# A change to a kernel

A Trainium2 kernel in Tile for eight cores. Each change is traced through the code before it is run; then its result is given, and at the end why.

## The inputs

From the reference program:

~~~python
kernel_name = 'mk_adaln_d1_jaxref_r8_9622e4'
~~~

The reference program's inputs, by name, type and shape, before any split over the cores:

~~~text
L0_attn_input: bfloat16 [8, 512, 128]
L0_attn_qkv: bfloat16 [128, 3, 16, 64]
L0_attn_q_bias: bfloat16 [16, 64]
L0_attn_positional: bfloat16 [32, 16, 64]
L0_attn_out_kernel: bfloat16 [1024, 128]
L0_attn_out_bias: bfloat16 [128]
L0_ffn_Wg: bfloat16 [128, 16]
L0_ffn_bg: bfloat16 [16]
L0_ffn_W1: bfloat16 [16, 128, 512]
L0_ffn_b1: bfloat16 [16, 512]
L0_ffn_W2: bfloat16 [16, 512, 128]
L0_ffn_b2: bfloat16 [16, 128]
L0_c: bfloat16 [8, 128]
L0_wmod: bfloat16 [128, 768]
~~~

## The kernel

This version passes the check below. Lines that stand in the diff are not repeated here, as marked.

~~~python
import numpy as np
import ml_dtypes
import concourse.bass as bass
import concourse.tile as tile
from concourse import mybir
BF = mybir.dt.bfloat16
F16 = mybir.dt.float16
F32 = mybir.dt.float32
I32 = mybir.dt.int32
ALU = mybir.AluOpType
AF = mybir.ActivationFunctionType
AX = mybir.AxisListType
S, D, NH, HS, NF = 512, 128, 16, 64, 32
NE, HID, CAP = 16, 512, 256
NT = 4
SLOT = 32
NOV = 15
NSLOT = 1024
QS = float((3.0 * D * HS * NH) ** -0.25)
OS = float((NH * HS * D) ** -0.25)
KAPPA = float(np.sqrt(2.0) * NF ** -0.5 * HS ** -0.5)
MAGIC = 12582912.0
OFF = [0, 512, 896, 1152]
UNITS = [[0], [1], [2, 3]]
def input_shard_spec():
    b = ("core_a", "core_b", "hbm")
    return {"L0_attn_input": (b, None, None), "L0_c": (b, None)}
def _tables():
    pos = np.arange(S, dtype=np.float64)[:, None]
    idx = np.arange(NF)[None, :]
    ang = pos * 1250 ** (-(idx // 2 * 2) / NF)
    sn, cs = np.sin(ang).T, np.cos(ang).T
    even = (np.arange(NF) % 2 == 0)[:, None]
    key = np.where(even, sn, cs)
    t1 = np.where(even, -cs, cs) * (KAPPA * QS)
    t2 = sn * (KAPPA * QS)
    one = np.ones((64, S))
    ta = np.concatenate([one, t1, t2])
    tb = np.concatenate([t1, t2, one])
    swap = np.zeros((128, 32))
    swap[np.arange(32), np.arange(32) ^ 1] = 1
    small = np.concatenate([np.eye(128), swap, np.triu(np.ones((128, 128)), 1)], axis=1)
    bf = ml_dtypes.bfloat16
    return small.astype(bf), np.concatenate([ta, tb], axis=1).astype(bf), np.concatenate([key, key]).astype(bf)
def kernel(tc, ins, outs):
    nc = tc.nc
    V, A, G, T, SY = nc.vector, nc.scalar, nc.gpsimd, nc.tensor, nc.sync
    out = outs[0]
    pid = V.partition_id()
    tabs = _tables()
    smalld = nc.inline_tensor(tabs[0], name="tsmall")
    rotd = nc.inline_tensor(tabs[1], name="trot")
    keyd = nc.inline_tensor(tabs[2], name="tkey")
    with (
        tc.tile_pool(name="sb", bufs=1) as sb,
        tc.tile_pool(name="wk", bufs=2) as wk,
        tc.tile_pool(name="ps", bufs=1, space=bass.MemoryType.PSUM) as ps,
    ):
        def pS():
            return ps.tile([128, 2, 512], F32, name="pS", tag="S", bufs=2)
        def pO(shape=(128, 512), dt=F32):
            return ps.tile(list(shape), dt, name="pO", tag="O", bufs=2)
        def pT(dt=F32, n=512):
            return ps.tile([128, n], dt, name="pT", tag="T", bufs=2)
        def tl(shape, dt, name):
            return sb.tile(shape, dt, name=name)
        warm = tl([128, 512], BF, "warm")
        V.memset(warm[:], 1.0)
        ones = warm[:, 0:128]
# ... lines 70 to 76 stand in the diff
        SY.dma_start(out=tab[:], in_=smalld[:, :])
        wmod = tl([128, 768], BF, "wmod")
        A.dma_start(out=wmod[:], in_=ins["L0_wmod"][:, :])
        qkv = tl([128, 3, 1024], BF, "qkv")
        def ldqkv(i):
            SY.dma_start(out=qkv[:, i, :], in_=ins["L0_attn_qkv"][:, i].rearrange("d n h -> d (n h)"))
        ldqkv(0)
        posn = tl([32, 1024], BF, "posn")
        A.dma_start(out=posn[:], in_=ins["L0_attn_positional"][:, :, :].rearrange("f n h -> f (n h)"))
        qbr = tl([8, 128], BF, "qbr")
        A.dma_start(out=qbr[:], in_=ins["L0_attn_q_bias"][:, :].rearrange("(g a) h -> g (a h)", a=2))
        ldqkv(1)
        rot = tl([128, 2, 512], BF, "rot")
        SY.dma_start(out=rot[:].rearrange("p a b -> p (a b)"), in_=rotd[:, :])
        NK = 3
        KA = [tl([128, 512], BF, f"KA{s}") for s in range(NK)]
        KB = [tl([128, 512], BF, f"KB{s}") for s in range(NK)]
        for s in range(NK):
            SY.dma_start(out=KA[s][64:128, :], in_=keyd[:, :])
# ... lines 96 to 101 stand in the diff
        SY.dma_start(out=wo[:], in_=ins["L0_attn_out_kernel"][:, :].rearrange("(g p) d -> p g d", p=128))
        wg = tl([128, NE], BF, "wg")
# ... lines 104 to 111 stand in the diff
        w2 = tl([128, NE, 4, D], BF, "w2")
        def ldw(i):
            e0 = (i % 4) * 4
            if i < 4:
                SY.dma_start(out=w1[:, e0:e0 + 4, :], in_=ins["L0_ffn_W1"][e0:e0 + 4].rearrange("e d h -> d e h"))
            else:
                SY.dma_start(out=w2[:, e0:e0 + 4].rearrange("p e a b -> p e (a b)"), in_=ins["L0_ffn_W2"][e0:e0 + 4].rearrange("e (p c) d -> p e (c d)", c=4))
        ident = tab[:, 0:128]
        swap = tab[:, 128:160]
        triS = tab[:, 160:288]
        V1 = tl([128, NT, NH, 65], BF, "V1")
# ... lines 123 to 176 stand in the diff
        modc = tl([128, 6], F32, "modc")
        V.tensor_copy(modc[:], pm[:, 0:6])
# ... lines 179 to 189 stand in the diff
            T.transpose(ptp[:, g * 64 + 32:g * 64 + 64], posn[:, g * 128:(g + 1) * 128], swap[0:32, :])
# ... lines 191 to 196 stand in the diff
        for g in range(8):
# ... lines 198 to 212 stand in the diff
        def proj_v(t, hf, eng):
            pv_ = pT()
            T.matmul(pv_[:], lhsT=hT[:, t * 128:(t + 1) * 128], rhs=qkv[:, 2, hf * 512:(hf + 1) * 512], start=True, stop=True)
            eng(V1[:, t, hf * 8:(hf + 1) * 8, 0:64], pv_[:].rearrange("p (n h) -> p n h", h=64))
        def proj_q1(g, ab):
            pq = pT()
            T.matmul(pq[:], lhsT=WQ[:, g, ab, :], rhs=hT[:], start=True, stop=True)
            q = wk.tile([128, S], BF, name=f"Q{ab}", tag=f"Q{ab}", bufs=2)
            V.scalar_tensor_tensor(q[:], pq[:], bc[:, ab, g:g + 1], rot[:, ab, :], op0=ALU.add, op1=ALU.mult)
            return q
        def proj_k(g, direct):
            s = g % NK
            pk = pT()
            T.matmul(pk[:], lhsT=qkv[:, 1, g * 128:(g + 1) * 128], rhs=hT[:], start=True, stop=True)
            if direct:
                A.mul(KA[s][0:64, :], pk[0:64, :], KSC)
                V.tensor_scalar(KB[s][64:128, :], pk[64:128, :], KSC, None, op0=ALU.mult)
            else:
                k2 = wk.tile([128, S], BF, name="k2", tag="k2", bufs=2)
                A.mul(k2[:], pk[:], KSC)
                SY.dma_start(out=KA[s][0:64, :], in_=k2[0:64, :])
                SY.dma_start(out=KB[s][64:128, :], in_=k2[64:128, :])
        oT = tl([128, 8, S], BF, "oT")
        rinv = tl([128, 8, NT, 2], F32, "rinv")
        def newPT():
            return wk.tile([128, 2, 1280], BF, name="PT", tag="PT", bufs=2)
        def score_unit(g, Q, PT, u, negm=None):
            K = (KA[g % NK], KB[g % NK])
            sp = pS()
            n = 0
            for j in u:
                w = S - 128 * j
                for ab in range(2):
                    T.matmul(sp[:, ab, n:n + w], lhsT=K[ab][:, j * 128:(j + 1) * 128], rhs=Q[ab][:, j * 128:S], start=True, stop=negm is None)
                    if negm is not None:
                        T.matmul(sp[:, ab, n:n + w], lhsT=ident[0:2, ab:ab + 1].to_broadcast([2, 128]), rhs=negm[:, j * 128:S], start=False, stop=True)
                n += w
            o0 = OFF[u[0]]
            A.activation(PT[:, :, o0:o0 + n], sp[:, :, 0:n], AF.Exp)
            for j in u:
                blk = PT[:, :, OFF[j]:OFF[j] + 128]
                G.affine_select(blk, blk, pattern=[[0, 2], [1, 128]], compare_op=ALU.is_ge, fill=0.0, base=0, channel_multiplier=-1)
        def newON():
            return wk.tile([128, NT, 128], BF, name="oN", tag="oN", bufs=2)
        def pv_half(g, PT, oN, b):
            o = pO((128, 2, 2, 65))
            for ii in range(2):
                i = 2 * b + ii
                for ab in range(2):
                    for j in range(i + 1):
                        c0 = OFF[j] + (i - j) * 128
                        T.matmul(o[:, ii, ab, :], lhsT=PT[:, ab, c0:c0 + 128], rhs=V1[:, j, 2 * g + ab, :], start=(j == 0), stop=(j == i))
            ri = rinv[:, g, 2 * b:2 * b + 2, :]
            V.reciprocal(ri, o[:, :, :, 64])
            dst = oN[:, 2 * b:2 * b + 2, :].rearrange("p i (a h) -> p i a h", a=2)
            V.tensor_tensor(dst, o[:, :, :, 0:64], ri.unsqueeze(3).to_broadcast([128, 2, 2, 64]), op=ALU.mult)
        def transp(g, oN, engs):
            pt = pT(BF, 512)
            n = len(engs)
            for h in range(n):
# ... lines 273 to 280 stand in the diff
                T.matmul(pg[:, i * 128:(i + 1) * 128], lhsT=sil[:].to_broadcast([128, 128]), rhs=wmod[:, k * 128:(k + 1) * 128], start=True, stop=True)
            A.copy(graw[:], pg[:, 0:256])
        graw = tl([128, 256], F32, "graw")
        gsg = tl([128, 256], F32, "gsg")
        gmag = tl([128, 256], F32, "gmag")
        gab = tl([128, 2, 128], F32, "gab")
        wos = tl([128, 8, D], BF, "wos")
        gas = tl([128, D], F32, "gas")
        gob = tl([128, D], F32, "gob")
        gobh = tl([128, D], BF, "gobh")
        gobl = tl([128, D], BF, "gobl")
        iof = tl([128, NSLOT], F16, "iof")
        io16 = tl([128, 16], F32, "io16")
        rev16 = tl([128, 16], F32, "rev16")
# ... lines 295 to 304 stand in the diff
            lambda: G.tensor_tensor(gmag[:], graw[:], gsg[:], op=ALU.mult),
            lambda: G.tensor_scalar(gmag[:], gmag[:], 0.25, None, op0=ALU.max),
            lambda: G.tensor_tensor(gab[:].rearrange("p a b -> p (a b)"), gmag[:], gsg[:], op=ALU.mult),
            lambda: G.tensor_scalar(gas[:], gab[:, 0, :], QS * OS, None, op0=ALU.mult),
            lambda: G.tensor_tensor(wos[:, 0:4], wo[:, 0:4], gas[:].unsqueeze(1).to_broadcast([128, 4, D]), op=ALU.mult),
            lambda: G.tensor_tensor(wos[:, 4:8], wo[:, 4:8], gas[:].unsqueeze(1).to_broadcast([128, 4, D]), op=ALU.mult),
            lambda: G.tensor_tensor(gob[:], gab[:, 0, :], ob[:], op=ALU.mult),
            lambda: G.tensor_copy(gobh[:], gob[:]),
            lambda: G.tensor_tensor(gobl[:], gob[:], gobh[:], op=ALU.subtract),
            lambda: G.tensor_copy(iof[:, 0:512], ioi[:, 0:512]),
            lambda: G.tensor_copy(iof[:, 512:1024], ioi[:, 512:1024]),
            lambda: G.tensor_copy(io16[:], ioi[:, 0:16]),
# ... lines 317 to 327 stand in the diff
            for _ in range(n):
                if gsteps:
                    gsteps.pop(0)()
        proj_k(0, True)
        Qn = [proj_q1(0, 0), proj_q1(0, 1)]
        proj_k(1, False)
        PTs, oNs = {}, {}
        for g in range(8):
            Q = Qn
# ... lines 337 to 380 stand in the diff
            outproj(g)
        pv_half(7, PTs[7], oNs[7], 1)
        for g in range(4, 6):
            outproj(g)
# ... lines 385 to 403 stand in the diff
            negmask = tl([128, 128], BF, "negmask")
            G.memset(negmask[:], 0.0)
            G.affine_select(negmask[:], negmask[:], pattern=[[-1, 128]], compare_op=ALU.is_ge, fill=-1e30, base=0, channel_multiplier=1)
            residual()
            for g in range(8):
                proj_k(g, True)
                Q = [proj_q1(g, 0), proj_q1(g, 1)]
                K = (KA[g % NK], KB[g % NK])
                mx8 = wk.tile([128, NT, 2], BF, name="mx8", tag="mx8", bufs=1)
                for i in range(NT):
                    sp = pS()
                    n = (i + 1) * 128
                    for ab in range(2):
                        T.matmul(sp[:, ab, 0:n], lhsT=Q[ab][:, i * 128:n], rhs=K[ab][:, 0:n], start=True, stop=False)
                        T.matmul(sp[:, ab, i * 128:n], lhsT=ident, rhs=negmask[:], start=False, stop=True)
                    V.tensor_reduce(mx8[:, i, :], sp[:, :, 0:n], axis=AX.X, op=ALU.max)
                pn = pO((128, 512), BF)
                for i in range(NT):
                    T.transpose(pn[0:2, i * 128:(i + 1) * 128], mx8[:, i, :], ident)
                negm = wk.tile([2, S], BF, name="negm", tag="negm", bufs=1)
                V.tensor_scalar(negm[:], pn[0:2, :], -1.0, None, op0=ALU.mult)
                PT = newPT()
                for u in UNITS:
                    score_unit(g, Q, PT, u, negm)
# ... lines 428 to 459 stand in the diff
            T.matmul(pr[:, 0:64].rearrange("p (a b) -> p a b", b=16), lhsT=triS, rhs=oh[:, j, :].unsqueeze(1).to_broadcast([128, NT, 16]), start=(j == 0), stop=False, skip_group_check=True)
        for j in range(NT):
            T.matmul(pr[:, j * 16:64].rearrange("p (a b) -> p a b", b=16), lhsT=ident, rhs=oh[:, j, :].unsqueeze(1).to_broadcast([128, NT - j, 16]), start=False, stop=(j == NT - 1), skip_group_check=True)
        n1 = tl([128, 16], I32, "n1")
        V.tensor_scalar(n1[:], pn_[:, 0:16], 1.0, -1.0, op0=ALU.max, op1=ALU.add)
# ... lines 465 to 552 stand in the diff
                T.matmul(p[:, s * 128:(s + 1) * 128], lhsT=ebc(hf, 4 * s, 4 * s + 4), rhs=b2[:], start=(s == 0), stop=False, skip_group_check=True)
            for s in range(4):
                for hc in range(4):
                    for c in range(4):
                        u = 4 * s + c
                        if hf and u >= NOV:
                            continue
                        w = (wov2 if hf else w2)[:, u, hc, :]
# ... lines 561 to 593 stand in the diff
            cc.remote_dma_broadcast_einops(allx[:].rearrange("p r t d -> p r (t d)"), fin[:].rearrange("p t d -> p (t d)"), remote_sem=recv, repeat="R p f -> S p R f")
            cc.wait_inc(recv, 16, acquire=[allx[:]])
        SY.dma_start(out=out[:, :, :].rearrange("b (p t) d -> p b t d", t=NT), in_=allx[:])
~~~

## The check

Each version is built for the chip and then run in the instruction-level simulator with its race detector on. The run must end, and the outputs must be finite and agree with the reference within bounds. A version can fail by a data race, a semaphore race, a deadlock, NaN or inf, wrong values, a read of memory that it has not written, or a refusal by the build. The simulator fills memory that was never written with NaN and refuses most reads of bytes that still belong to an earlier tile. Tile gives a tile its slot at its first write; tiles of one tag take their slots in the order in which the code first writes them, while other ready work may be reordered; a deadlock over slots is found when the kernel is built.

## Change 1, to the kernel above

~~~diff
--- before.py
+++ after.py
@@ -70,7 +70,7 @@
         scr = tl([128, 1], F32, "scr")
         A.activation(scr[:], warm[:, 0:1], AF.Exp)
         x = tl([128, NT, D], BF, "x")
-        SY.dma_start(out=x[:], in_=ins["L0_attn_input"][0].rearrange("(p t) d -> p t d", t=NT))
+        SY.dma_start(out=x[:], in_=ins["L0_attn_input"][0].rearrange("(t p) d -> p t d", p=128))
         cT = tl([128, 1], BF, "cT")
         A.dma_start(out=cT[:], in_=ins["L0_c"][:, :].rearrange("o d -> d o"))
         tab = tl([128, 288], BF, "tab")
@@ -96,6 +96,8 @@
             SY.dma_start(out=KB[s][0:64, :], in_=keyd[:, :])
             if s == 0:
                 ldqkv(2)
+        xr = tl([128, NT, D], BF, "xr")
+        SY.dma_start(out=xr[:], in_=ins["L0_attn_input"][0].rearrange("(p t) d -> p t d", t=NT))
         ob = tl([128, D], BF, "ob")
         SY.dma_start(out=ob[:], in_=ins["L0_attn_out_bias"][:].unsqueeze(0).to_broadcast([128, D]))
         wo = tl([128, 8, D], BF, "wo")
@@ -104,8 +106,10 @@
         SY.dma_start(out=wg[:], in_=ins["L0_ffn_Wg"][:, :])
         bg = tl([1, NE], BF, "bg")
         SY.dma_start(out=bg[:], in_=ins["L0_ffn_bg"][:].unsqueeze(0))
-        b1 = tl([NE, HID], BF, "b1")
-        SY.dma_start(out=b1[:], in_=ins["L0_ffn_b1"][:, :])
+        b1 = tl([128, HID], BF, "b1")
+        G.memset(b1[:], 0.0)
+        for k in range(4):
+            SY.dma_start(out=b1[32 * k:32 * k + NE, :], in_=ins["L0_ffn_b1"][:, :])
         b2 = tl([NE, D], BF, "b2")
         SY.dma_start(out=b2[:], in_=ins["L0_ffn_b2"][:, :])
         w1 = tl([128, NE, 512], BF, "w1")
@@ -123,54 +127,40 @@
         G.memset(V1[:, :, :, 64:65], 1.0)
         onesf = tl([128, 16], F32, "onesf")
         G.memset(onesf[:], 1.0)
+        half = tl([128, NT], F32, "half")
+        G.memset(half[:], -0.5)
+        fb = tl([1, 1], F32, "fb")
+        G.memset(fb[:], 255.5)
         ioi = tl([128, NSLOT], I32, "ioi")
         G.iota(ioi[:], pattern=[[1, NSLOT]], base=0, channel_multiplier=0)
         pidi = tl([128, 8], I32, "pidi")
         G.iota(pidi[:], pattern=[[128, 8]], base=0, channel_multiplier=1)
-        def layernorm(src, xh, nm):
+        def moments(src, nm):
             st = wk.tile([128, NT, 6], F32, name="st" + nm, tag="lnst")
             mv = wk.tile([128, NT, 2], F32, name="mv" + nm, tag="lnmv")
             for t in range(NT):
                 V.bn_stats(st[:, t, :], src[:, t, :])
             for t in range(NT):
                 V.bn_aggr(mv[:, t, :], st[:, t, :])
+            rs = wk.tile([128, NT], F32, name="rs" + nm, tag="lnrs")
             ve = wk.tile([128, NT], F32, name="ve" + nm, tag="lnve")
-            V.tensor_scalar(ve[:], mv[:, :, 1], 1e-5, None, op0=ALU.add)
-            yi = wk.tile([128, NT], I32, name="yi" + nm, tag="lnyi")
-            V.tensor_scalar(yi[:], ve[:].bitcast(I32), -0.5, 1595932665.0, op0=ALU.mult, op1=ALU.add)
-            y = yi[:].bitcast(F32)
-            for it, (c0, c1) in enumerate(((0.703952253, 0.703952253 * 2.38924456), (0.5, 1.5), (0.5, 1.5))):
-                q = wk.tile([128, NT], F32, name=f"q{it}" + nm, tag=f"lnq{it}")
-                V.tensor_tensor(q[:], y, y, op=ALU.mult)
-                V.scalar_tensor_tensor(q[:], q[:], -c0, ve[:], op0=ALU.mult, op1=ALU.mult)
-                rs = wk.tile([128, NT], F32, name=f"rs{it}" + nm, tag=f"lnrs{it}")
-                V.scalar_tensor_tensor(rs[:], q[:], c1, y, op0=ALU.add, op1=ALU.mult)
-                y = rs[:]
-            for t in range(NT):
-                V.tensor_scalar(xh[:, t, :], src[:, t, :], mv[:, t, 0:1], y[:, t:t + 1], op0=ALU.subtract, op1=ALU.mult)
+            G.tensor_scalar(ve[:], mv[:, :, 1], 1e-5, None, op0=ALU.add)
+            G.tensor_tensor(rs[:], ve[:], half[:], op=ALU.pow)
+            return mv, rs
         ET = mybir.EngineType
         man = tc.manual_schedule(engines={ET.PE, ET.Activation, ET.DVE, ET.Pool})
         man.__enter__()
         pw0 = pS()
-        for _ in range(9):
+        for _ in range(7):
             T.matmul(pw0[:, 0, :], lhsT=ones, rhs=warm[:], start=True, stop=True)
         th = tl([128, 1], F32, "th")
         A.activation(th[:], cT[:], AF.Tanh, scale=0.5)
         xh = tl([128, NT, D], BF, "xh")
-        layernorm(x, xh, "a")
+        mva, rsa = moments(x, "a")
         sl = tl([128, 1], F32, "sl")
         V.tensor_scalar(sl[:], th[:], 1.0, 0.5, op0=ALU.add, op1=ALU.mult)
         sil = tl([128, 1], BF, "sil")
         V.tensor_tensor(sil[:], sl[:], cT[:], op=ALU.mult)
-        WQ = tl([128, 8, 2, 128], BF, "WQ")
-        wqv = qkv[:, 0, :].rearrange("p (g a c) -> p g a c", a=2, c=64)
-        G.tensor_copy(WQ[:, :, 0, 0:64], wqv[:, :, 0, :])
-        G.tensor_copy(WQ[:, :, 1, 64:128], wqv[:, :, 1, :])
-        ptq = pO((128, 1024), BF)
-        for g in range(8):
-            T.transpose(ptq[:, g * 128:(g + 1) * 128], qkv[:, 0, g * 128:(g + 1) * 128], ident)
-        wqT = tl([128, 8, 128], BF, "wqT")
-        A.copy(wqT[:].rearrange("p a b -> p (a b)"), ptq[:])
         pm = pT()
         for k in range(6):
             T.matmul(pm[:, k:k + 1], lhsT=wmod[:, k * 128:(k + 1) * 128], rhs=sil[:], start=True, stop=True)
@@ -179,11 +169,17 @@
         ca1 = tl([128, 2], F32, "ca1")
         V.tensor_scalar(ca1[:, 0:1], modc[:, 1:2], 1.0, None, op0=ALU.add)
         V.tensor_scalar(ca1[:, 1:2], modc[:, 4:5], 1.0, None, op0=ALU.add)
-        ptr = pT(BF, 512)
         for t in range(NT):
-            T.transpose(ptr[:, t * 128:(t + 1) * 128], xh[:, t, :], ident)
-        hT = tl([128, S], BF, "hT")
-        V.tensor_scalar(hT[:].rearrange("p (q t) -> p t q", t=NT), ptr[:].rearrange("p (t q) -> p t q", t=NT), ca1[:, 0:1], modc[:, 0:1], op0=ALU.mult, op1=ALU.add)
+            V.tensor_scalar(xh[:, t, :], x[:, t, :], mva[:, t, 0:1], rsa[:, t:t + 1], op0=ALU.subtract, op1=ALU.mult)
+        WQ = tl([128, 8, 2, 128], BF, "WQ")
+        wqv = qkv[:, 0, :].rearrange("p (g a c) -> p g a c", a=2, c=64)
+        G.tensor_copy(WQ[:, :, 0, 0:64], wqv[:, :, 0, :])
+        G.tensor_copy(WQ[:, :, 1, 64:128], wqv[:, :, 1, :])
+        ptq = pO((128, 1024), BF)
+        wqT = tl([128, 8, 128], BF, "wqT")
+        for g in range(8):
+            T.transpose(ptq[:, g * 128:(g + 1) * 128], qkv[:, 0, g * 128:(g + 1) * 128], ident)
+        A.copy(wqT[:, 0:4, :].rearrange("p a b -> p (a b)"), ptq[:, 0:512])
         ptp = pO((128, 1024), BF)
         for g in range(8):
             T.transpose(ptp[:, g * 64:g * 64 + 32], posn[:, g * 128:(g + 1) * 128], ident[0:32, 0:32])
@@ -191,6 +187,12 @@
         T.transpose(ptp[:, 512:520], qbr[:], ident[0:8, 0:8])
         posT = tl([128, 8, 64], BF, "posT")
         A.copy(posT[:].rearrange("p a b -> p (a b)"), ptp[:, 0:512])
+        ptr = pT(BF, 512)
+        for t in range(NT):
+            T.transpose(ptr[:, t * 128:(t + 1) * 128], xh[:, t, :], ident)
+        V.tensor_copy(wqT[:, 4:8, :].rearrange("p a b -> p (a b)"), ptq[:, 512:1024])
+        hT = tl([128, S], BF, "hT")
+        V.tensor_scalar(hT[:], ptr[:], ca1[:, 0:1], modc[:, 0:1], op0=ALU.mult, op1=ALU.add)
         qbc = tl([128, 8], BF, "qbc")
         V.tensor_copy(qbc[:], ptp[:, 512:520])
         pw = pS()
@@ -198,15 +200,15 @@
             for ab in range(2):
                 r = slice(ab * 64, ab * 64 + 64)
                 T.matmul(pw[:, ab, g * 64:(g + 1) * 64], lhsT=wqT[r, g, :], rhs=posT[r, g, :], start=True, stop=True)
-        pcb = pT()
-        for g in range(8):
-            T.matmul(pcb[64:128, g:g + 1], lhsT=posT[0:64, g, :], rhs=qbc[0:64, g:g + 1], start=True, stop=True)
-            T.matmul(pcb[0:64, 8 + g:9 + g], lhsT=posT[64:128, g, :], rhs=qbc[64:128, g:g + 1], start=True, stop=True)
         A.copy(WQ[:, :, 0, 64:128], pw[:, 0, :].rearrange("p (g c) -> p g c", g=8))
         V.tensor_copy(WQ[:, :, 1, 0:64], pw[:, 1, :].rearrange("p (g c) -> p g c", g=8))
         bc = tl([128, 2, 8], F32, "bc")
         V.tensor_scalar(bc[0:64, 0, :], qbc[0:64, :], 1.0 / QS, None, op0=ALU.mult)
         V.tensor_scalar(bc[64:128, 1, :], qbc[64:128, :], 1.0 / QS, None, op0=ALU.mult)
+        pcb = pO()
+        for g in range(8):
+            T.matmul(pcb[64:128, g:g + 1], lhsT=posT[0:64, g, :], rhs=qbc[0:64, g:g + 1], start=True, stop=True)
+            T.matmul(pcb[0:64, 8 + g:9 + g], lhsT=posT[64:128, g, :], rhs=qbc[64:128, g:g + 1], start=True, stop=True)
         V.tensor_scalar(bc[64:128, 0, :], pcb[64:128, 0:8], 1.0 / QS, None, op0=ALU.mult)
         V.tensor_scalar(bc[0:64, 1, :], pcb[0:64, 8:16], 1.0 / QS, None, op0=ALU.mult)
         KSC = QS * QS / 8.0
@@ -273,8 +275,8 @@
                 i0, i1 = h * NT // n, (h + 1) * NT // n
                 for i in range(i0, i1):
                     T.transpose(pt[:, i * 128:(i + 1) * 128], oN[:, i, :], ident)
-                dst = oT[:, g, :].rearrange("p (t q) -> p q t", t=NT)[:, 32 * i0:32 * i1, :]
-                engs[h](dst, pt[:, i0 * 128:i1 * 128].rearrange("p (q t) -> p q t", t=NT))
+                dst = oT[:, g, i0 * 128:i1 * 128]
+                engs[h](dst, pt[:, i0 * 128:i1 * 128])
         def gates_a():
             pg = pT()
             for i, k in enumerate((2, 5)):
@@ -295,10 +297,14 @@
         e32 = tl([128, 16], F32, "e32")
         e32m = tl([128, 16], F32, "e32m")
         pidf = tl([128, 8], F32, "pidf")
-        E = tl([16, NSLOT], BF, "E")
+        E = tl([128, NSLOT], BF, "E")
         lmask = tl([128, 16], F32, "lmask")
         identh = tl([128, 128], F16, "identh")
         ctx = tl([128, 16], F32, "ctx")
+        sbc = tl([128, 1], BF, "sbc")
+        cvec = tl([128, 16], F32, "cvec")
+        pidm = tl([128, 1], F32, "pidm")
+        pidmi = tl([128, 1], I32, "pidmi")
         gsteps = [
             lambda: G.tensor_scalar(gsg[:], graw[:], 0.0, 2.0, op0=ALU.is_ge, op1=ALU.mult),
             lambda: G.tensor_scalar(gsg[:], gsg[:], -1.0, None, op0=ALU.add),
@@ -317,11 +323,12 @@
             lambda: G.tensor_scalar(rev16[:], io16[:], -1.0, 16.0, op0=ALU.mult, op1=ALU.add),
             lambda: G.tensor_scalar(e32[:], io16[:], 32.0, -1.0, op0=ALU.mult, op1=ALU.add),
             lambda: G.tensor_scalar(e32m[:], io16[:], 32.0, -480.0, op0=ALU.mult, op1=ALU.add),
-            lambda: G.tensor_copy(pidf[:], pidi[:]),
-            lambda: G.tensor_scalar(E[:, 0:512].rearrange("p (a b) -> p a b", b=SLOT), io16[0:16, :].unsqueeze(2).to_broadcast([16, 16, SLOT]), pidf[0:16, 0:1], None, op0=ALU.is_equal),
+            lambda: (G.tensor_copy(pidf[:], pidi[:]), V.tensor_scalar(pidmi[:], pidi[:, 0:1], 31, None, op0=ALU.bitwise_and), G.tensor_copy(pidm[:], pidmi[:])),
+            lambda: G.tensor_scalar(E[:, 0:512].rearrange("p (a b) -> p a b", b=SLOT), io16[:].unsqueeze(2).to_broadcast([128, 16, SLOT]), pidm[:, 0:1], None, op0=ALU.is_equal),
             lambda: G.memset(lmask[:, 0:8], 1.0),
             lambda: G.memset(lmask[:, 8:16], 0.0),
             lambda: G.memset(ctx[:, 0:1], 0.0),
+            lambda: G.tensor_copy(sbc[:], modc[:, 3:4]),
             lambda: G.tensor_copy(identh[:], ident),
         ]
         def gstep(n):
@@ -337,44 +344,45 @@
             Qn = [None, None]
             PTs[g] = newPT()
             score_unit(g, Q, PTs[g], UNITS[0])
-            if g == 0:
-                for t in range(NT):
-                    proj_v(t, 0, V.tensor_copy if t % 2 == 0 else A.copy)
-            if g >= 2:
-                transp(g - 2, oNs[g - 2], [V.tensor_copy if g % 2 == 0 else A.copy])
+            if g < 7:
+                Qn = [proj_q1(g + 1, 0), proj_q1(g + 1, 1)]
             if g >= 1:
                 oNs[g - 1] = newON()
                 pv_half(g - 1, PTs[g - 1], oNs[g - 1], 0)
-            if g < 7:
-                Qn[0] = proj_q1(g + 1, 0)
             score_unit(g, Q, PTs[g], UNITS[1])
+            if g == 0:
+                for t in range(2):
+                    proj_v(t, 0, V.tensor_copy if t % 2 == 0 else A.copy)
             if g >= 1:
                 pv_half(g - 1, PTs[g - 1], oNs[g - 1], 1)
-            if g < 7:
-                Qn[1] = proj_q1(g + 1, 1)
             score_unit(g, Q, PTs[g], UNITS[2])
+            if g == 0:
+                for t in range(2, 4):
+                    proj_v(t, 0, V.tensor_copy if t % 2 == 0 else A.copy)
+            if g >= 2:
+                transp(g - 2, oNs[g - 2], [V.tensor_copy])
             if g < 6:
                 proj_k(g + 2, False)
-            if g == 0:
+            if g == 1:
                 gates_a()
-            if g < 4:
-                proj_v(g, 1, A.copy if g % 2 == 0 else V.tensor_copy)
+            if 0 < g < 5:
+                proj_v(g - 1, 1, A.copy if g % 2 == 0 else V.tensor_copy)
             gstep(4)
             ldw(g)
         py = pT()
         pyf = py[:]
         def residual():
-            T.matmul(pyf, lhsT=ident, rhs=x[:].rearrange("p a b -> p (a b)"), start=True, stop=False, skip_group_check=True)
+            T.matmul(pyf, lhsT=ident, rhs=xr[:].rearrange("p a b -> p (a b)"), start=True, stop=False, skip_group_check=True)
             for gg in (gobh, gobl):
                 T.matmul(pyf.rearrange("p (a b) -> p a b", b=D), lhsT=ones[0:1, :], rhs=gg[0:1, :].unsqueeze(1).to_broadcast([1, NT, D]), start=False, stop=False, skip_group_check=True)
         def outproj(g):
             for t in range(NT):
-                T.matmul(pyf[:, t * 128:(t + 1) * 128], lhsT=oT[:, g, t * 128:(t + 1) * 128], rhs=wos[:, g, :], start=False, stop=(g == 7), skip_group_check=True)
+                T.matmul(pyf[:, t * 128:(t + 1) * 128], lhsT=oT[:, g, :].rearrange("p (q t) -> p t q", t=NT)[:, t, :], rhs=wos[:, g, :], start=False, stop=(g == 7), skip_group_check=True)
         x1 = tl([128, NT, D], F32, "x1")
         xh2 = tl([128, NT, D], BF, "xh2")
         pyv = pyf.rearrange("p (a b) -> p a b", b=D)
         residual()
-        transp(6, oNs[6], [A.copy])
+        transp(6, oNs[6], [V.tensor_copy])
         oNs[7] = newON()
         pv_half(7, PTs[7], oNs[7], 0)
         for g in range(4):
@@ -385,19 +393,34 @@
         transp(7, oNs[7], [A.copy, V.tensor_copy])
         ok1 = tl([128, 64], F32, "ok1")
         rv = rinv[:].rearrange("p a b c -> p (a b c)")
-        V.tensor_scalar(ok1[:], rv, 1e-30, None, op0=ALU.is_ge)
+        G.tensor_scalar(ok1[:], rv, 1e-30, None, op0=ALU.is_ge)
+        ok2 = tl([128, 64], F32, "ok2")
+        G.tensor_scalar(ok2[:], rv, 1e25, None, op0=ALU.is_le)
         ok = tl([128, 64], BF, "ok")
-        V.scalar_tensor_tensor(ok[:], rv, 1e25, ok1[:], op0=ALU.is_le, op1=ALU.mult)
+        G.tensor_tensor(ok[:], ok1[:], ok2[:], op=ALU.mult)
         outproj(6)
+        outproj(7)
         pf = pO()
         T.matmul(pf[0:1, 0:64], lhsT=ones[:, 0:1], rhs=ok[:], start=True, stop=True)
-        outproj(7)
-        okm = tl([1, 1], F32, "okm")
-        V.tensor_reduce(okm[:], pf[0:1, 0:64], axis=AX.X, op=ALU.min)
+        bad64 = tl([1, 64], F32, "bad64")
         bad = tl([1, 1], I32, "bad")
-        V.tensor_scalar(bad[:], okm[:], 127.5, None, op0=ALU.is_lt)
-        layernorm(pyv, xh2, "b")
-        A.copy(x1[:].rearrange("p a b -> p (a b)"), pyf)
+        badf = tl([1, 1], F32, "badf")
+        A.activation(bad64[:], pf[0:1, 0:64], AF.Relu, scale=-2.0, bias=fb[:], accum_out=badf[:])
+        A.copy(bad[:], badf[:])
+        xc = tl([128, NT, D], BF, "xc")
+        nmr = tl([128, NT], F32, "nmr")
+        def ln2():
+            mv, rs = moments(pyv, "b")
+            ng = wk.tile([128, NT], F32, name="ng", tag="ng", bufs=1)
+            V.tensor_scalar(ng[:], mv[:, :, 0], -1.0, None, op0=ALU.mult)
+            for t in range(2):
+                V.tensor_scalar(xc[:, t, :], pyv[:, t, :], ng[:, t:t + 1], None, op0=ALU.add)
+            for t in range(2, 4):
+                A.activation(xc[:, t, :], pyv[:, t, :], AF.Identity, bias=ng[:, t:t + 1])
+            G.tensor_copy(rs2[:], rs[:])
+            G.tensor_tensor(nmr[:], ng[:], rs[:], op=ALU.mult)
+        rs2 = tl([128, NT], F32, "rs2")
+        ln2()
         man.__exit__(None, None, None)
         flag = nc.values_load(bad[0:1, 0:1], min_val=0, max_val=1)
         with tc.If(flag > 0):
@@ -428,32 +451,48 @@
                 oN = newON()
                 pv_half(g, PT, oN, 0)
                 pv_half(g, PT, oN, 1)
-                transp(g, oN, [A.copy])
+                transp(g, oN, [V.tensor_copy])
                 outproj(g)
-            layernorm(pyv, xh2, "b")
-            A.copy(x1[:].rearrange("p a b -> p (a b)"), pyf)
+            ln2()
+        man = tc.manual_schedule(engines={ET.PE, ET.Activation, ET.DVE, ET.Pool, ET.SP})
+        man.__enter__()
+        pcv = pO()
+        T.matmul(pcv[:, 0:16], lhsT=sbc[:].to_broadcast([128, 128]), rhs=wg[:], start=True, stop=False)
+        T.matmul(pcv[:, 0:16], lhsT=ones[0:1, :], rhs=bg[:], start=False, stop=True)
+        A.copy(cvec[:], pcv[:, 0:16])
         ptr2 = pT(BF, 512)
         for t in range(NT):
-            T.transpose(ptr2[:, t * 128:(t + 1) * 128], xh2[:, t, :], ident)
+            T.transpose(ptr2[:, t * 128:(t + 1) * 128], xc[:, t, :], ident)
         h2T = tl([128, S], BF, "h2T")
-        V.tensor_scalar(h2T[:], ptr2[:], ca1[:, 1:2], modc[:, 3:4], op0=ALU.mult, op1=ALU.add)
-        pl = pT()
+        V.tensor_scalar(h2T[:, 0:256], ptr2[:, 0:256], ca1[:, 1:2], None, op0=ALU.mult)
+        A.activation(h2T[:, 256:512], ptr2[:, 256:512], AF.Identity, scale=ca1[:, 1:2])
+        pl = pO()
         for t in range(NT):
-            T.matmul(pl[:, t * 16:(t + 1) * 16], lhsT=h2T[:, t * 128:(t + 1) * 128], rhs=wg[:], start=True, stop=False)
-            T.matmul(pl[:, t * 16:(t + 1) * 16], lhsT=ones[0:1, :], rhs=bg[:], start=False, stop=True)
-        L = pl[:, 0:64].rearrange("p (a b) -> p a b", b=16)
+            T.matmul(pl[:, t * 16:(t + 1) * 16], lhsT=h2T[:, t * 128:(t + 1) * 128], rhs=wg[:], start=True, stop=True)
+        L = tl([128, NT, 16], F32, "L")
+        for t in range(NT):
+            V.scalar_tensor_tensor(L[:, t, :], pl[:, t * 16:(t + 1) * 16], rs2[:, t:t + 1], cvec[:], op0=ALU.mult, op1=ALU.add)
+        for t in range(NT):
+            A.activation(xh2[:, t, :], pyv[:, t, :], AF.Identity, bias=nmr[:, t:t + 1], scale=rs2[:, t:t + 1])
         mx = tl([128, NT], F32, "mx")
-        V.tensor_reduce(mx[:], L, axis=AX.X, op=ALU.max)
+        V.tensor_reduce(mx[:], L[:], axis=AX.X, op=ALU.max)
         Dl = tl([128, NT, 16], F32, "Dl")
-        V.tensor_tensor(Dl[:], L, mx[:].unsqueeze(2).to_broadcast([128, NT, 16]), op=ALU.subtract)
+        V.tensor_tensor(Dl[:], L[:], mx[:].unsqueeze(2).to_broadcast([128, NT, 16]), op=ALU.subtract)
         tie = tl([128, NT, 16], F32, "tie")
         V.scalar_tensor_tensor(tie[:], Dl[:], 0.0, rev16[:].unsqueeze(1).to_broadcast([128, NT, 16]), op0=ALU.is_ge, op1=ALU.mult)
+        Ex = tl([128, NT, 16], F32, "Ex")
+        A.activation(Ex[:], Dl[:], AF.Exp)
         mt = tl([128, NT], F32, "mt")
         V.tensor_reduce(mt[:], tie[:], axis=AX.X, op=ALU.max)
         oh = tl([128, NT, 16], BF, "oh")
         V.tensor_tensor(oh[:], tie[:], mt[:].unsqueeze(2).to_broadcast([128, NT, 16]), op=ALU.is_equal)
-        pr = pT()
-        pn_ = pO()
+        gs = tl([128, NT], F32, "gs")
+        V.tensor_reduce(gs[:], Ex[:], axis=AX.X, op=ALU.add)
+        gt = tl([128, NT], F32, "gt")
+        V.reciprocal(gt[:], gs[:])
+        A.copy(x1[:].rearrange("p a b -> p (a b)"), pyf)
+        pr = pO()
+        pn_ = pT()
         for j in range(NT):
             T.matmul(pn_[:, 0:16], lhsT=ones, rhs=oh[:, j, :], start=(j == 0), stop=(j == NT - 1))
         for j in range(NT):
@@ -465,88 +504,79 @@
         te = tl([128, 16], I32, "te")
         V.tensor_scalar(te[:], n1[:], 5, None, op0=ALU.arith_shift_right)
         V.tensor_tensor_scan(ctx[:, 1:16], onesf[:, 0:15], te[:, 0:15], 0.0, op0=ALU.mult, op1=ALU.add)
+        cnt = tl([128, 16], F32, "cnt")
+        A.copy(cnt[:], pn_[:, 0:16])
+        rk = tl([128, NT, 16], F32, "rk")
+        prv = pr[:, 0:64].rearrange("p (a b) -> p a b", b=16)
+        A.copy(rk[:], prv)
+        d2 = tl([128, NT, 16], F32, "d2")
+        V.tensor_tensor(d2[:], prv, e32[:].unsqueeze(1).to_broadcast([128, NT, 16]), op=ALU.add)
+        ba = tl([128, 16], F32, "ba")
+        V.scalar_tensor_tensor(ba[:], ctx[:], float(SLOT), e32m[:], op0=ALU.mult, op1=ALU.subtract)
         cmp = tl([128, 16, 15], F32, "cmp")
         V.tensor_tensor(cmp[:], ctx[:, 1:16].unsqueeze(1).to_broadcast([128, 16, 15]), io16[:].unsqueeze(2).to_broadcast([128, 16, 15]), op=ALU.is_le)
+        d1 = tl([128, NT, 16], F32, "d1")
+        V.scalar_tensor_tensor(d1[:], prv, 32.5, ba[:].unsqueeze(1).to_broadcast([128, NT, 16]), op0=ALU.is_gt, op1=ALU.mult)
         tef = tl([128, 16], I32, "tef")
         with nc.allow_low_precision(reason="integer counts"):
             V.tensor_reduce(tef[:], cmp[:], axis=AX.X, op=ALU.add)
-        wov1 = tl([128, NOV, 512], BF, "wov1")
-        wov2 = tl([128, NOV, 4, D], BF, "wov2")
-        regs = [SY.alloc_register(f"te{i}") for i in range(NOV)]
-        SY.load(regs, tef[0:1, 0:NOV])
-        ev = [SY.snap(r, min_val=0, max_val=NE - 1) for r in regs]
-        for u in range(NOV):
-            SY.dma_start(out=wov1[:, u, :], in_=ins["L0_ffn_W1"][bass.ds(ev[u], 1)].rearrange("e d h -> d (e h)"))
-        for u in range(NOV):
-            SY.dma_start(out=wov2[:, u].rearrange("p a b -> p (a b)"), in_=ins["L0_ffn_W2"][bass.ds(ev[u], 1)].rearrange("e (p c) d -> p (e c d)", c=4))
-        ba = tl([128, 16], F32, "ba")
-        V.scalar_tensor_tensor(ba[:], ctx[:], float(SLOT), e32m[:], op0=ALU.mult, op1=ALU.subtract)
-        d1 = tl([128, NT, 16], F32, "d1")
-        prv = pr[:, 0:64].rearrange("p (a b) -> p a b", b=16)
-        V.scalar_tensor_tensor(d1[:], prv, 32.5, ba[:].unsqueeze(1).to_broadcast([128, NT, 16]), op0=ALU.is_gt, op1=ALU.mult)
-        d2 = tl([128, NT, 16], F32, "d2")
-        V.tensor_tensor(d2[:], prv, e32[:].unsqueeze(1).to_broadcast([128, NT, 16]), op=ALU.add)
         V.tensor_tensor(d1[:], d1[:], d2[:], op=ALU.add)
         V.tensor_tensor(d1[:], d1[:], oh[:], op=ALU.mult)
         dest = tl([128, NT], F32, "dest")
         V.tensor_reduce(dest[:], d1[:], axis=AX.X, op=ALU.add)
+        wov1 = tl([128, NOV, 512], BF, "wov1")
+        wov2 = tl([128, NOV, 4, D], BF, "wov2")
+        def dyn(eng, u0, u1):
+            regs = [eng.alloc_register(f"te{i}") for i in range(u0, u1)]
+            eng.load(regs, tef[0:1, u0:u1])
+            return [eng.snap(r, min_val=0, max_val=NE - 1) for r in regs]
+        def cp1(fn, v, u):
+            fn(wov1[:, u, :], w1[:, bass.ds(v, 1), :].rearrange("p a b -> p (a b)"))
+        def cp2(fn, v, u):
+            fn(wov2[:, u].rearrange("p a b -> p (a b)"), w2[:, bass.ds(v, 1)].rearrange("p e a b -> p (e a b)"))
+        every = tl([128, 8, 16], F32, "every")
+        sps = list(range(0, 8))
+        evs = dyn(SY, 0, 15)
+        for u in sps:
+            SY.dma_start(out=wov1[:, u, :], in_=ins["L0_ffn_W1"][bass.ds(evs[u], 1)].rearrange("e d h -> d (e h)"))
+        for u in range(8):
+            SY.dma_start(out=wov2[:, u].rearrange("p a b -> p (a b)"), in_=ins["L0_ffn_W2"][bass.ds(evs[u], 1)].rearrange("e (p c) d -> p (e c d)", c=4))
+        eva = dyn(A, 8, 12)
+        for u in range(8, 11):
+            cp1(A.copy, eva[u - 8], u)
+        desth = tl([128, NT], F16, "desth")
+        G.tensor_copy(desth[:], dest[:])
         sel = tl([128, 2, NT, 512], BF, "sel")
         for hf in range(2):
             for t in range(NT):
                 V.tensor_scalar(sel[:, hf, t, :], iof[:, hf * 512:(hf + 1) * 512], dest[:, t:t + 1], None, op0=ALU.is_equal)
+            if hf == 0:
+                V.tensor_scalar(E[:, 512:1024].rearrange("p (a b) -> p a b", b=SLOT), tef[:].unsqueeze(2).to_broadcast([128, 16, SLOT]), pidm[:, 0:1], None, op0=ALU.is_equal)
+        evg = dyn(G, 11, 15)
+        for u in range(11, 15):
+            cp1(G.tensor_copy, evg[u - 11], u)
         xs = tl([128, NSLOT], BF, "xs")
-        px = pS()
-        for hf in range(2):
-            for t in range(NT):
-                T.matmul(px[:, hf, :], lhsT=xh2[:, t, :], rhs=sel[:, hf, t, :], start=(t == 0), stop=(t == NT - 1))
-            A.activation(xs[:, hf * 512:(hf + 1) * 512], px[:, hf, :], AF.Identity, bias=modc[:, 3:4], scale=ca1[:, 1:2])
-        V.tensor_scalar(E[:, 512:1024].rearrange("p (a b) -> p a b", b=SLOT), tef[0:16, :].unsqueeze(2).to_broadcast([16, 16, SLOT]), pidf[0:16, 0:1], None, op0=ALU.is_equal)
-        cnt = tl([128, 16], F32, "cnt")
-        A.copy(cnt[:], pn_[:, 0:16])
-        every = tl([128, 8, 16], F32, "every")
-        with tc.collective(replica_groups=[list(range(8))], shared_outs=[every[:]], sems=1) as cc:
-            (recv,) = cc.sems
-            cc.remote_dma_broadcast_einops(every[:], cnt[:], remote_sem=recv, repeat="R p f -> S p R f")
-            cc.wait_inc(recv, 16, acquire=[every[:]])
-        desth = tl([128, NT], F16, "desth")
-        V.tensor_copy(desth[:], dest[:])
-        pdb = pO()
-        for t in range(NT):
-            T.matmul(pdb[:, t * 128:(t + 1) * 128], lhsT=desth[:, t:t + 1].to_broadcast([128, 128]), rhs=identh[:], start=True, stop=True)
-        db = tl([128, S], F16, "db")
-        A.copy(db[:], pdb[:])
-        P2 = tl([128, 8, S], BF, "P2")
-        for s in range(8):
-            V.tensor_scalar(P2[:, s, :], db[:], pidf[:, s:s + 1], None, op0=ALU.is_equal)
-        Ex = tl([128, NT, 16], F32, "Ex")
-        A.activation(Ex[:], Dl[:], AF.Exp)
-        gs = tl([128, NT], F32, "gs")
-        V.tensor_reduce(gs[:], Ex[:], axis=AX.X, op=ALU.add)
-        gt = tl([128, NT], F32, "gt")
-        V.reciprocal(gt[:], gs[:])
-        em = tl([128, 8, 16], F32, "em")
-        V.tensor_tensor(em[:], every[:], lmask[:, bass.ds(8 - pid, 8)].unsqueeze(2).to_broadcast([128, 8, 16]), op=ALU.mult)
-        base = tl([128, 16], F32, "base")
-        V.tensor_reduce(base[:], em[:].rearrange("p r e -> p e r"), axis=AX.X, op=ALU.add)
-        gp = tl([128, NT, 16], F32, "gp")
-        V.tensor_tensor(gp[:], prv, base[:].unsqueeze(1).to_broadcast([128, NT, 16]), op=ALU.add)
-        V.tensor_tensor(gp[:], gp[:], oh[:], op=ALU.mult)
-        gpos = tl([128, NT], F32, "gpos")
-        V.tensor_reduce(gpos[:], gp[:], axis=AX.X, op=ALU.add)
-        gk = tl([128, NT], F32, "gk")
-        V.scalar_tensor_tensor(gk[:], gpos[:], float(CAP), gt[:], op0=ALU.is_le, op1=ALU.mult)
-        def ebc(hf, n0, n1):
-            return E[:, hf * 512 + n0 * SLOT:hf * 512 + n1 * SLOT]
-        def hcs(ap, hc):
-            return ap.rearrange("p (q c) -> p c q", c=4)[:, hc, :]
         hh = tl([128, 4, NSLOT], BF, "hh")
         y = tl([128, 8, D], BF, "y")
         gbb = gab[:, 1, :].unsqueeze(1).to_broadcast([128, 4, D])
+        def ebc(hf, n0, n1):
+            return E[0:16, hf * 512 + n0 * SLOT:hf * 512 + n1 * SLOT]
+        def hcs(ap, hc):
+            return ap.rearrange("p (q c) -> p c q", c=4)[:, hc, :]
+        def b1mm(dst, hf):
+            for hc in range(4):
+                r = slice(32 * hc, 32 * hc + 32)
+                T.matmul(dst[hc], lhsT=hcs(b1[r, :], hc), rhs=E[r, hf * 512:(hf + 1) * 512], start=True, stop=False, skip_group_check=True)
         def relu(k, dst, src):
             if k:
                 A.activation(dst, src, AF.Relu)
             else:
                 V.tensor_scalar(dst, src, 0.0, None, op0=ALU.max)
+        def sort(hf):
+            px = pT()
+            for t in range(NT):
+                T.matmul(px[:], lhsT=xh2[:, t, :], rhs=sel[:, hf, t, :], start=(t == 0), stop=(t == NT - 1))
+            A.activation(xs[:, hf * 512:(hf + 1) * 512], px[:], AF.Identity, bias=modc[:, 3:4], scale=ca1[:, 1:2])
         def ffn2(hf):
             p = pT()
             for s in range(4):
@@ -561,33 +591,70 @@
                         c0 = hf * 512 + u * SLOT
                         T.matmul(p[c * 32:(c + 1) * 32, s * 128:(s + 1) * 128], lhsT=hh[:, hc, c0:c0 + SLOT], rhs=w, start=False, stop=(hc == 3), skip_group_check=True, tile_position=(0, c * 32))
             V.tensor_tensor(y[:, hf * 4:(hf + 1) * 4, :], p[:].rearrange("p (a b) -> p a b", a=4), gbb, op=ALU.mult)
-        for hp in range(2):
-            ph = pS()
-            for k in range(2):
-                hc = 2 * hp + k
-                T.matmul(ph[:, k, :], lhsT=hcs(b1[:], hc), rhs=ebc(0, 0, 16), start=True, stop=False, skip_group_check=True)
-                for u in range(16):
-                    T.matmul(ph[:, k, u * SLOT:(u + 1) * SLOT], lhsT=hcs(w1[:, u, :], hc), rhs=xs[:, u * SLOT:(u + 1) * SLOT], start=False, stop=True, skip_group_check=True)
-                relu(k, hh[:, hc, 0:512], ph[:, k, :])
+        P2 = tl([128, 8, S], BF, "P2")
+        db = tl([128, S], F16, "db")
+        def p2(s):
+            V.tensor_scalar(P2[:, s, :], db[:], pidf[:, s:s + 1], None, op0=ALU.is_equal)
+        phs = [pS(), pS()]
+        bank = [phs[hc // 2][:, hc % 2, :] for hc in range(4)]
+        b1mm(bank, 0)
+        sort(0)
+        sort(1)
+        pdb = pO()
+        for t in range(NT):
+            T.matmul(pdb[:, t * 128:(t + 1) * 128], lhsT=desth[:, t:t + 1].to_broadcast([128, 128]), rhs=identh[:], start=True, stop=True)
+        A.copy(db[:], pdb[:])
+        for hc in range(4):
+            for u in range(16):
+                T.matmul(bank[hc][:, u * SLOT:(u + 1) * SLOT], lhsT=hcs(w1[:, u, :], hc), rhs=xs[:, u * SLOT:(u + 1) * SLOT], start=False, stop=True, skip_group_check=True)
+            relu(hc % 2, hh[:, hc, 0:512], bank[hc])
+            if hc % 2 == 0:
+                p2(hc)
+                p2(hc + 1)
         phd = [pS(), pS()]
-        for hc in range(4):
-            T.matmul(phd[hc // 2][:, hc % 2, :], lhsT=hcs(b1[:], hc), rhs=ebc(1, 0, 16), start=True, stop=False, skip_group_check=True)
+        bank = [phd[hc // 2][:, hc % 2, :] for hc in range(4)]
+        b1mm(bank, 1)
+        evv = dyn(V, 8, 15)
+        for u in range(8, 12):
+            cp2(V.tensor_copy, evv[u - 8], u)
+        for u in range(12, 15):
+            cp2(G.tensor_copy, evg[u - 11], u)
+        ffn2(0)
         for u0, u1 in ((0, 8), (8, 15)):
             for u in range(u0, u1):
                 for hc in range(4):
-                    T.matmul(phd[hc // 2][:, hc % 2, u * SLOT:(u + 1) * SLOT], lhsT=hcs(wov1[:, u, :], hc), rhs=xs[:, 512 + u * SLOT:512 + (u + 1) * SLOT], start=False, stop=True, skip_group_check=True)
+                    T.matmul(bank[hc][:, u * SLOT:(u + 1) * SLOT], lhsT=hcs(wov1[:, u, :], hc), rhs=xs[:, 512 + u * SLOT:512 + (u + 1) * SLOT], start=False, stop=True, skip_group_check=True)
             for k in range(2):
                 relu(k, hh[:, 2 * k:2 * k + 2, 512 + u0 * SLOT:512 + u1 * SLOT], phd[k][:, :, u0 * SLOT:u1 * SLOT])
-        ffn2(0)
-        ffn2(1)
-        fin = tl([128, NT, D], BF, "fin")
-        pz = pT()
-        for hf in range(2):
+            p2(4 + u0 // 4)
+            p2(5 + u0 // 4)
+        pz = pO()
+        def unsort(hf):
             for i in range(NT):
                 for s in range(4 * hf, 4 * hf + 4):
                     T.matmul(pz[:, i * 128:(i + 1) * 128], lhsT=P2[:, s, i * 128:(i + 1) * 128], rhs=y[:, s, :], start=(i == 0 and s == 0), stop=(s == 7), skip_group_check=True)
+        unsort(0)
+        ffn2(1)
+        with tc.collective(replica_groups=[list(range(8))], shared_outs=[every[:]], sems=1) as cc:
+            (recv,) = cc.sems
+            cc.remote_dma_broadcast_einops(every[:], cnt[:], remote_sem=recv, repeat="R p f -> S p R f")
+            cc.wait_inc(recv, 16, acquire=[every[:]])
+        em = tl([128, 8, 16], F32, "em")
+        V.tensor_tensor(em[:], every[:], lmask[:, bass.ds(8 - pid, 8)].unsqueeze(2).to_broadcast([128, 8, 16]), op=ALU.mult)
+        base = tl([128, 16], F32, "base")
+        V.tensor_reduce(base[:], em[:].rearrange("p r e -> p e r"), axis=AX.X, op=ALU.add)
+        gp = tl([128, NT, 16], F32, "gp")
+        V.tensor_tensor(gp[:], rk[:], base[:].unsqueeze(1).to_broadcast([128, NT, 16]), op=ALU.add)
+        V.tensor_tensor(gp[:], gp[:], oh[:], op=ALU.mult)
+        gpos = tl([128, NT], F32, "gpos")
+        V.tensor_reduce(gpos[:], gp[:], axis=AX.X, op=ALU.add)
+        gk = tl([128, NT], F32, "gk")
+        V.scalar_tensor_tensor(gk[:], gpos[:], float(CAP), gt[:], op0=ALU.is_le, op1=ALU.mult)
+        unsort(1)
+        fin = tl([128, NT, D], BF, "fin")
         for i in range(NT):
             V.scalar_tensor_tensor(fin[:, i, :], pz[:, i * 128:(i + 1) * 128], gk[:, i:i + 1], x1[:, i, :], op0=ALU.mult, op1=ALU.add)
+        man.__exit__(None, None, None)
         allx = tl([128, 8, NT, D], BF, "allx")
         with tc.collective(replica_groups=[list(range(8))], shared_outs=[allx[:]], sems=1) as cc:
             (recv,) = cc.sems
~~~

### Trace

1. Hunks in order.
 - Load of `x`: rows regrouped from `(p t)` to `(t p)`.
 - New `xr` holds the old `(p t)` layout. `b1` grows to [128, HID], zeroed on Pool, with four DMA row blocks.
 - `half` and `fb` are new. `layernorm` becomes `moments`, with add and `pow` on Pool. Warmup matmuls drop from 9 to 7. The WQ and wqT work moves.
 - `ptr`, `hT`, and `pcb` (tag T to tag O) move.
 - `transp` writes contiguous columns of `oT`.
 - `E` grows to 128 rows. `sbc`, `cvec`, `pidm`, `pidmi` are new, and the `gsteps` list changes.
 - Head loop: projections move, `gates_a` goes from g == 0 to g == 1, and `proj_v` of the second half is shifted by one trip.
 - `residual` reads `xr`; `outproj` reads `oT` with stride 4.
 - Tail: `ok`, `bad` and `ln2`; a second manual schedule including SP; gating logits from `xc`; PSUM tags O and T reassigned; overflow weights copied on chip by three engines; the count collective moved late.

2. Token order. `x` at partition p, block t now holds token t*128+p. `ptr` block t therefore gives columns t*128+q in token order, so `hT[:]` can be a plain scaled copy of `ptr`. `xr` at partition p, block t holds token 4p+t. `outproj` takes `oT[:, g, :].rearrange("p (q t) -> p t q", t=NT)[:, t, :]`, columns 4q+t, which land on partition q, block t. This matches `xr` and the output's `(p t)`. The two layouts agree.

3. `b1` and `E`. Is a padded row harmful? `G.memset(b1[:], 0.0)` covers all 128 rows before the DMAs write rows 32k to 32k+15. `pidm` is partition & 31, so rows 16 to 31 of each group hold 16 to 31, while `io16` and `tef` lie in 0 to 15. Those `E` rows are 0 against a `b1` of 0. The matmul over 32 rows adds nothing extra.

4. PSUM tag O, early part: `ptq`, `ptp`, `pcb`, two slots of one bank. `pcb` needs the `ptq` slot; its readers are the `A.copy` of columns 0:512 and the `V.tensor_copy` of columns 512:1024, both written before the `pcb` matmuls and not depending on `pcb`. The matmuls into `pw` wait for `wqT` and `posT`, which earlier instructions supply. No cycle forms.

5. `gates_a` and its consumers, since its trip moved. The only write of `graw` is inside `gates_a`: `A.copy(graw[:], pg[:, 0:256])`. The list begins `lambda: G.tensor_scalar(gsg[:], graw[:], 0.0, 2.0, op0=ALU.is_ge, op1=ALU.mult)`, and its third entry is `G.tensor_tensor(gmag[:], graw[:], gsg[:], op=ALU.mult)`. Who calls it first? The loop holds `if g == 1: gates_a()`, followed by an unconditional `gstep(4)`.

6. Trip g = 0 by hand: scores for head pair 0, `Qn` for pair 1, four `proj_v` calls of half 0, and `proj_k(2, False)`. The test `g == 1` is false, so `gates_a` is not called. Then `gstep(4)` runs `for _ in range(n): if gsteps: gsteps.pop(0)()`, popping four entries: `gsg` from `graw`, `gsg` minus 1, `gmag` from `graw` times `gsg`, and `gmag` max 0.25. Two of these read `graw`.
 Trip g = 1: `gates_a` now runs and writes `graw`; the next `gstep(4)` pops `gab`, `gas` and the two `wos` products. No entry reads `graw` again.

7. Could something order the write first anyway? Dependencies are taken from the order in which the code writes the accesses, so the Pool reads at g = 0 precede the ACT copy at g = 1; the copy becomes a write after a read. The manual schedule names both Pool and Activation, so the code's order is held on each. `graw = tl([128, 256], F32, "graw")` sits in a `bufs=1` pool and the `tile()` call fills nothing. Before the change, `if g == 0: gates_a()` stood ahead of that trip's `gstep(4)`. The removed condition was the one that put the write first. No printed line pre-fills `graw`, and the loop body and `gstep` are printed in full.

8. What the read meets: 128 x 256 fp32 never written, in a tile that has not yet had its first write. If it has an address at all, the bytes are the NaN fill or another tile's. Had it run on, `gsg` would be -1 wherever `graw` is NaN, `gmag` would not hold the gate magnitude, and `gab` would spoil `wos`, `gob` and the FFN scale. The read is met before any of those.

9. Remaining `gsteps`: the list has 24 entries (2 gsg, 12 through `io16`, 10 after), and 8 trips pop up to 32, so all run. The `sbc` entry reads `modc`, already written. The tuple entry reads `pidi`, written by the iota. Only the `graw` entries lose their producer.

10. Later PSUM tags. Tag T: `py` holds one slot until `A.copy(x1...)`; `transp`, `ptr2` and `pn_` use the other, and both are free for `sort` and `ffn2` afterward. Tag O: `pr`, `pdb`, `pz` each reuse a slot whose readers (`cvec`, `L`, `rk`/`d2`/`d1`) stand earlier. Tag S: `phs` is drained by the four `relu` calls before `phd` is first written. No slot cycle shows.

11. `proj_v` shift: half 1 block g-1 is made in trips 1 to 4. `pv_half` for g = 4 runs in trip 5 and reads heads 8 and up, so every half 1 block is written in time. `V1` half 0 is complete in trip 0 before `pv_half(0)` in trip 1. This part holds.

12. Flag: Relu(255.5 - 2·count) gives 0 when count is 128 and at least 1.5 at 127 or less. A summed value above 1 exceeds `max_val=1` but matters only on the fallback path. The Trainium skill gives ScalarE an accumulator output, so the form is available.

13. Weighing. The certain fault is the Pool read of `graw` in trip 0, before its only write in trip 1; it happens on every schedule and every core, early in the kernel, ahead of the routing tail. Wrong gate values would be only its consequence. The forecast is that the check stops on a read of memory never written; a refusal by the builder on the same read, or NaN reported first, are the less likely labels.

Verdict before the run: it reads memory that it has not written, or goes out of bounds (chance of passing: 4 in 100).

### Result

The version read memory that it had not written, or went out of bounds.

~~~text
concourse.bass_interp.WorkerFailure: Worker process crashed during simulation: 1 (exit code 1), 2 (exit code 1), 3 (exit code 1), 4 (exit code 1), 5 (exit code 1), 6 (exit code 1), 7 (exit code 1), 8 (exit code 1)
Worker 1 raised RuntimeError: Attempt to read data for sbuf tensor graw_305 (id: 55) accessed memory that's uninitialized
(The other workers' errors are in this exception's `raised`, and on stderr.)
~~~

## Trying a fix

Steps 5 to 7 found this fault: `graw_305` in worker 1's line is the tile `graw`, popped for reading by `gstep(4)` in trip 0, before `gates_a` writes it in trip 1. The repair must put that first write ahead of the reads; skipping the trip 0 pops keeps the moved `gates_a`.

~~~diff
--- before.py
+++ after.py
@@ -368,5 +368,6 @@
             if 0 < g < 5:
                 proj_v(g - 1, 1, A.copy if g % 2 == 0 else V.tensor_copy)
-            gstep(4)
+            if g >= 1:
+                gstep(4)
             ldw(g)
         py = pT()
~~~

Trip 1 now runs `gates_a` before its first pops, so `graw` is filled. Seven trips can pop 28 entries against the 24 listed; the last four leave in trip 6, ahead of the tail that reads them. No tile or space is added. The main risk is a fault hidden until now in the rewritten tail: registers loaded on four engines, row groups at 96, or the late count collective. Chance of passing: 66 in 100.

The patched version passed the check.

The run confirms that the kernel passes once trip 0 pops nothing; it was not run on a chip. The patch cures the fault: `gates_a()` in trip 1 now precedes the first pop. It gives up the pops of trip 0, so every entry, also one that does not need `graw`, is popped one trip later. Moving `gates_a()` back to trip 0 would also put the write ahead of the reads, at the price of that line of the change; that was not run.

## Why change 1 failed

The rule is that dependencies follow the order in which the code writes the accesses: a read written ahead of the first write gets no edge from it, and the later copy becomes a write after a read. The message and the code's order bear it out here. Before the change, `gates_a()` stood ahead of `gstep(4)` in trip 0; that order was the protection.

A chip would be harmed (not run): the entries that read `graw` would use leftover SBUF bytes and never run again, so `gab`, and through it `wos`, `gob` and the FFN scale, would not hold the gates.

The trace in hindsight. Steps 5 to 7 decided it: the single writer of `graw`, the trip count by hand, and the dependency direction.

The message settles the doubts left open in steps 8 and 13: the read met uninitialized bytes of `graw` itself, not another tile's data, and the build did not refuse it. The pass of the patched version agrees with steps 3, 4, 10 and 11, in the simulator only. The trace did not examine the registers loaded on four engines or the late count collective; for these only that pass speaks. Step 12's fallback flag above `max_val=1` was raised without a verdict; the patched version still has those lines, and no printed result shows that path being taken.

To carry over. When a producer call is moved to a later loop trip, check each queue of deferred steps drained in the same loop: count by hand which entries the earlier trips pop and whether any of them reads what that producer writes.
